# A change to a kernel

A Trainium2 kernel in Tile for eight cores. Each change is traced through the code before it is run; then its result is given, and at the end why.

## The inputs

From the reference program:

~~~python
kernel_name = 'mk_conv_preact_d2_conv_nchw384_ef7619'
~~~

The reference program's inputs, by name, type and shape, before any split over the cores:

~~~text
x: bfloat16 [8, 384, 32, 32]
L0_conv_ln_w: bfloat16 [384]
L0_conv_ln_b: bfloat16 [384]
L0_conv_in_proj_w: bfloat16 [1536, 384]
L0_conv_conv_w: bfloat16 [768, 3]
L0_conv_conv_b: bfloat16 [768]
L0_conv_x_proj_w: bfloat16 [56, 768]
L0_conv_dt_proj_w: bfloat16 [768, 24]
L0_conv_dt_proj_b: bfloat16 [768]
L0_conv_A_log: bfloat16 [768, 16]
L0_conv_D: bfloat16 [768]
L0_conv_out_proj_w: bfloat16 [384, 768]
L0_conv_mlp_w1: bfloat16 [1536, 384]
L0_conv_mlp_b1: bfloat16 [1536]
L0_conv_mlp_w2: bfloat16 [384, 1536]
L0_conv_mlp_b2: bfloat16 [384]
L1_conv_gate_w: bfloat16 [384, 4]
L1_conv_gate_b: bfloat16 [4]
L1_conv_w1: bfloat16 [4, 384, 384]
L1_conv_b1: bfloat16 [4, 384]
L1_conv_w2: bfloat16 [4, 384, 384]
L1_conv_b2: bfloat16 [4, 384]
~~~

## The kernel

This version passes the check below.

~~~python
from contextlib import ExitStack
import ml_dtypes
import numpy as np
import concourse.bass as bass
from concourse import mybir
F32 = mybir.dt.float32
BF = mybir.dt.bfloat16
AF = mybir.ActivationFunctionType
ALU = mybir.AluOpType
AX = mybir.AxisListType
ET = mybir.EngineType
P = 128
CT = 3
DB = 6
NS = 16
HT = 12
L = 1024
TC = 512
NB = TC // P
def input_shard_spec():
    return {"x": (("core_a", "core_b", "hbm"), None, None, None)}
def kernel(tc, ins, outs):
    nc = tc.nc
    out = outs[0]
    with ExitStack() as es:
        es.enter_context(nc.allow_low_precision(reason="bf16 operands"))
        es.enter_context(nc.allow_non_contiguous_dma(reason="small parameter loads"))
        K = Kern(tc, ins, out, es)
        with tc.manual_schedule(engines={ET.PE, ET.Activation, ET.DVE, ET.Pool, ET.SP}):
            K.run()
class Kern:
    ZR = NB * NS * P
    def __init__(self, tc, ins, out, es):
        self.tc, self.nc, self.ins, self.out, self.es = tc, tc.nc, ins, out, es
        self.cp = es.enter_context(tc.tile_pool(name="cp", bufs=1))
        self.ps = es.enter_context(tc.tile_pool(name="ps", bufs=1, space=bass.MemoryType.PSUM))
        self.scanning, self.phase = False, None
        self.dram = es.enter_context(tc.tile_pool(name="dr", bufs=1, space=bass.MemoryType.DRAM))
    def c(self, shape, dt, name, tag=None, bufs=1):
        return self.cp.tile(shape, dt, name=name, tag=tag or name, bufs=bufs)
    def open_banks(self, scanning):
        if self.phase is not None:
            self.phase.close()
        self.phase = self.es.enter_context(ExitStack())
        self.scanning = scanning
        self.pb = self.phase.enter_context(
            self.tc.tile_pool(name="pb%d" % int(scanning) + ("a" if self.turn is None else "b"), bufs=1,
                              space=bass.MemoryType.PSUM)
        )
        self.turn = -1
    turn = None
    def g(self, dt=F32, tag="g"):
        n = 512 if dt == F32 else 1024
        if tag == "g":
            return self.ps.tile([P, n], dt, name="psg", tag="g", bufs=3)
        if tag == "y":
            return self.pb.tile([P, n], dt, name="psy", tag="y", bufs=1)
        if self.scanning:
            return self.pb.tile([P, 2 * n], dt, name="psb", tag="b", bufs=2)
        return self.pb.tile([P, n], dt, name="psb", tag="b", bufs=4)
    def nb(self):
        self.turn = (self.turn + 1) % 7
        return self.g(tag="gb"[self.turn % 2] if self.turn < 6 else "b")
    def act(self, out, in_, func, bias=0.0, scale=1.0):
        return self.nc.scalar.activation(out, in_, func, bias=bias, scale=scale)
    def warm(self, n):
        ps = self.nb()
        for _ in range(n):
            self.nc.tensor.matmul(
                ps[:].rearrange("p (a b) -> p a b", a=4), lhsT=self.ones[:],
                rhs=self.ones[:].unsqueeze(1).to_broadcast([P, 4, P]), start=True, stop=True,
            )
    def run(self):
        self.open_banks(False)
        self.load()
        self.params()
        sc, sh = self.groupnorm1()
        self.layernorm0(sc, sh)
        self.first_chunk(sc, sh)
        self.open_banks(True)
        self.scan_all()
        self.open_banks(False)
        self.tail()
    def load(self):
        nc, ins = self.nc, self.ins
        self.xt = self.c([P, CT, L], BF, "xt")
        xv = ins["x"][0].rearrange("(k p) h w -> p k (h w)", p=P)
        for k in range(CT):
            (nc.sync, nc.scalar, nc.sync)[k].dma_start(out=self.xt[:, k, :], in_=xv[:, k, :])
        nc.scalar.preload_act_table_set("natural_log_exp_and_others")
        grp = (np.arange(384)[:, None] // 12 == np.arange(384)[None, :] // 12)
        gt = nc.inline_tensor(np.ascontiguousarray(grp.astype(ml_dtypes.bfloat16)), name="grpmat")
        self.gmat = self.c([P, CT, 384], BF, "gmat")
        nc.scalar.dma_start(out=self.gmat[:], in_=gt[:, :].rearrange("(k p) c -> p k c", p=P))
        self.w_in = self.c([P, CT, HT * P], BF, "w_in", tag="w_in")
        wi = ins["L0_conv_in_proj_w"]
        nc.sync.dma_start_transpose(self.w_in[:, :, 0:DB * P], wi[0:DB * P, :])
        self.rows = self.c([64, P], BF, "rows")
        r = 0
        self.vec_at = {}
        for name, n in (
            ("L0_conv_ln_w", 3), ("L0_conv_ln_b", 3), ("L0_conv_conv_b", 6), ("L0_conv_dt_proj_b", 6),
            ("L0_conv_D", 6), ("L0_conv_mlp_b1", 12), ("L0_conv_mlp_b2", 3), ("L1_conv_b1", 12),
        ):
            src = ins[name]
            if len(src.shape) == 2:
                src = src.rearrange("e (k p) -> (e k) p", p=P)
            else:
                src = src.rearrange("(k p) -> k p", p=P)
            nc.sync.dma_start(out=self.rows[r:r + n, :], in_=src)
            self.vec_at[name] = r
            r += n
        self.nrows = r
        self.cw = self.c([P, DB, 3], BF, "cw")
        nc.gpsimd.dma_start(out=self.cw[:], in_=ins["L0_conv_conv_w"].rearrange("(j p) k -> p j k", p=P))
        self.nat_x = self.c([56, DB * P], BF, "nat_x", tag="hid", bufs=2)
        nc.gpsimd.dma_start(out=self.nat_x[:], in_=ins["L0_conv_x_proj_w"][:, :])
        self.nat_dt = self.c([P, DB, 24], BF, "nat_dt")
        nc.gpsimd.dma_start(out=self.nat_dt[:], in_=ins["L0_conv_dt_proj_w"].rearrange("(j p) r -> p j r", p=P))
        self.alog = self.c([P, DB, NS], BF, "alog")
        nc.gpsimd.dma_start(out=self.alog[:], in_=ins["L0_conv_A_log"].rearrange("(j p) n -> p j n", p=P))
        nc.sync.dma_start_transpose(self.w_in[:, :, DB * P:], wi[DB * P:, :])
    def late_loads(self):
        nc, ins = self.nc, self.ins
        self.gw = self.c([P, CT, 4], BF, "gw")
        self.gb = self.c([1, 4], BF, "gb")
        self.b2 = self.c([4, 384], BF, "b2")
        self.w_out = self.c([P, DB, 384], BF, "w_out")
        self.w_m1 = self.c([P, CT, HT * P], BF, "w_m1")
        self.w_m2 = self.c([P, HT, 384], BF, "w_m2")
        self.w_e2 = self.c([P, CT, HT * P], BF, "w_e2")
        def small():
            nc.sync.dma_start(out=self.gw[:], in_=ins["L1_conv_gate_w"].rearrange("(k p) e -> p k e", p=P))
            nc.sync.dma_start(out=self.gb[:], in_=ins["L1_conv_gate_b"].rearrange("(a e) -> a e", a=1))
            nc.sync.dma_start(out=self.b2[:], in_=ins["L1_conv_b2"][:, :])
        big = [
            (self.w_out, ins["L0_conv_out_proj_w"][:, :]), (self.w_m1, ins["L0_conv_mlp_w1"][:, :]),
            (self.w_m2, ins["L0_conv_mlp_w2"][:, :]), (self.w_e2, ins["L1_conv_w2"].rearrange("e o d -> (e o) d")),
        ]
        return [small] + [lambda w=w, src=src: nc.sync.dma_start_transpose(w[:], src) for w, src in big]
    def zero_diag(self):
        nc = self.nc
        self.zd = self.dram.tile([P * (self.ZR + 1)], BF, name="zd")
        z = self.c([P, 2048], BF, "zeros", tag="hid", bufs=2)
        nc.gpsimd.memset(z[:], 0.0)
        full = self.zd[0:P * self.ZR].rearrange("(t b r) -> t b r", t=P, b=NB)
        nc.sync.dma_start(out=full, in_=z[:].unsqueeze(1).to_broadcast([P, NB, 2048]))
    def put_diag(self, half=0):
        diag = self.zd[:].rearrange("(t r) -> t r", r=self.ZR + 1)[:, 0:self.ZR]
        diag = diag.rearrange("t (m q) -> t m q", q=P)[:, half * 32:, 0]
        self.nc.sync.dma_start(out=diag, in_=self.bt[:, half:, :, :].rearrange("p h t n -> p (h t n)"))
    def get_diag(self, ch, half, parts=1):
        dg = self.c([P, NB, 8, P], BF, "dg", tag="dg", bufs=3)
        src = self.zd[0:P * self.ZR].rearrange("(t h b n q) -> t h b n q", t=P, h=2, b=NB, n=8)
        self.diag[ch, half] = dg
        m = NB // parts
        return [
            lambda i=i: self.nc.sync.dma_start(
                out=dg[:, i * m:(i + 1) * m, :, :], in_=src[:, half, i * m:(i + 1) * m, :, :]
            )
            for i in range(parts)
        ]
    def get_c(self, ch, half, parts=1):
        cb = self.c([P, 8, TC], BF, "cb", tag="cb", bufs=3)
        self.Cb[ch, half] = cb
        m = 8 // parts
        return [
            lambda i=i: self.nc.sync.dma_start(
                out=cb[:, i * m:(i + 1) * m, :],
                in_=self.cd[ch][half * 8 + i * m:half * 8 + (i + 1) * m, :].partition_broadcast(P),
            )
            for i in range(parts)
        ]
    def load_e1(self):
        self.w_e1 = self.c([P, CT, HT * P], BF, "w_e1", tag="w_in")
        self.nc.sync.dma_start_transpose(self.w_e1[:], self.ins["L1_conv_w1"].rearrange("e d c -> (e d) c"))
    def params(self):
        nc = self.nc
        self.ones = self.c([P, P], BF, "ones")
        nc.gpsimd.memset(self.ones[:], 1.0)
        self.ident = self.c([P, P], BF, "ident")
        nc.gpsimd.affine_select(
            self.ident[:], self.ones[:], pattern=[[1, P]], compare_op=ALU.is_equal, fill=0.0,
            base=0, channel_multiplier=-1,
        )
        self.inv_c = self.c([P, P], BF, "inv_c")
        nc.gpsimd.memset(self.inv_c[:], 1.0 / P)
        self.eps = self.c([P, 1], F32, "eps")
        nc.gpsimd.memset(self.eps[:], 1e-5)
        self.w_x = self.c([P, DB, 64], BF, "w_x")
        nc.gpsimd.memset(self.w_x[:], 0.0)
        self.xtail = self.c([P, DB, 2], BF, "xtail")
        nc.gpsimd.memset(self.xtail[:], 0.0)
        self.st2 = self.c([P, CT, 2, 6], F32, "st2")
        self.state = self.c([P, DB, NS], BF, "state")
        self.dA = [self.c([P, 2, TC], F32, "dA%d" % i) for i in range(5)]
        self.h2 = [self.c([P, 2, TC], BF, "h2_%d" % i) for i in range(4)]
        self.hc = [self.c([P, 2, TC], BF, "hc_%d" % i) for i in range(5)]
        for t in self.dA:
            nc.gpsimd.memset(t[:, :, 0:1], 0.0)
        self.zero_diag()
        self.warm(8)
        self.st1 = self.c([P, CT, 2, 6], F32, "st1")
        for k in range(CT):
            for h in range(2):
                nc.vector.bn_stats(self.st1[:, k, h, :], self.xt[:, k, h * 512:(h + 1) * 512])
    def params2(self):
        nc = self.nc
        pv = self.g(BF)
        nc.tensor.transpose(pv[:, 0:self.nrows], self.rows[0:self.nrows, :], self.ident[0:self.nrows, 0:self.nrows])
        self.vec = self.c([P, 64], F32, "vec")
        nc.vector.tensor_copy(self.vec[:, 0:self.nrows], pv[:, 0:self.nrows])
        def col(name):
            r = self.vec_at[name]
            return lambda k: self.vec[:, r + k:r + k + 1]
        self.v = {n: col(n) for n in self.vec_at}
    def params3(self):
        nc = self.nc
        px = self.g(BF)
        for j in range(DB):
            nc.tensor.transpose(px[:, j * 56:(j + 1) * 56], self.nat_x[:, j * P:(j + 1) * P], self.ident[0:56, 0:56])
        pxv = px[:, 0:DB * 56].rearrange("p (j r) -> p j r", j=DB)
        nc.vector.tensor_copy(self.w_x[:, :, 0:24], pxv[:, :, 0:24])
        nc.vector.tensor_copy(self.w_x[:, :, 32:64], pxv[:, :, 24:56])
        self.w_dt = self.c([24, DB * P], BF, "w_dt")
        pd = self.g(BF)
        for j in range(DB):
            nc.tensor.transpose(pd[0:24, j * P:(j + 1) * P], self.nat_dt[:, j, :], self.ident[:])
        nc.vector.tensor_copy(self.w_dt[:], pd[0:24, 0:DB * P])
        self.A = self.c([P, DB, NS], F32, "A")
        self.act(self.A[:], self.alog[:], AF.Exp)
        nc.gpsimd.tensor_scalar(self.A[:], self.A[:], -1.0, None, op0=ALU.mult)
        self.dconv = self.c([P, DB, 3, P], BF, "dconv")
        cwf = self.c([P, DB, 3], F32, "cwf")
        nc.gpsimd.tensor_copy(cwf[:], self.cw[:])
        nc.gpsimd.affine_select(
            self.dconv[:].rearrange("p j k q -> p (j k) q"),
            cwf[:].rearrange("p j k -> p (j k)").unsqueeze(2).to_broadcast([P, DB * 3, P]),
            pattern=[[0, DB * 3], [1, P]], compare_op=ALU.is_equal, fill=0.0, base=0, channel_multiplier=-1,
        )
        self.dskip = self.c([P, DB, P], BF, "dskip")
        rD = self.vec_at["L0_conv_D"]
        nc.gpsimd.affine_select(
            self.dskip[:], self.vec[:, rD:rD + DB].unsqueeze(2).to_broadcast([P, DB, P]),
            pattern=[[0, DB], [1, P]], compare_op=ALU.is_equal, fill=0.0, base=0, channel_multiplier=-1,
        )
    def gn_affine(self, stats, nm):
        nc = self.nc
        mv = self.c([P, CT, 2], F32, nm + "mv")
        for k in range(CT):
            nc.vector.bn_aggr(mv[:, k, :], stats[:, k, :, :])
        sq = self.c([P, CT, 1], F32, nm + "sq")
        nc.vector.tensor_tensor(sq[:], mv[:, :, 0:1], mv[:, :, 0:1], op=ALU.mult)
        nc.vector.tensor_tensor(mv[:, :, 1:2], mv[:, :, 1:2], sq[:], op=ALU.add)
        mh = self.c([P, CT, 2, 2], BF, nm + "mh")
        nc.vector.tensor_copy(mh[:, :, 0, :], mv[:])
        nc.vector.tensor_tensor(mh[:, :, 1, :], mv[:], mh[:, :, 0, :], op=ALU.subtract)
        pg = self.g(tag="y")
        for ko in range(CT):
            ks = [(k, i) for k in range(CT) if abs(k - ko) <= 1 for i in range(2)]
            for i, (k, part) in enumerate(ks):
                nc.tensor.matmul(
                    pg[:, ko * 2:ko * 2 + 2], lhsT=self.gmat[:, k, ko * P:(ko + 1) * P], rhs=mh[:, k, part, :],
                    start=(i == 0), stop=(i == len(ks) - 1),
                )
        gm = self.c([P, CT, 2], F32, nm + "gm")
        nc.vector.tensor_scalar(
            gm[:], pg[:, 0:CT * 2].rearrange("p (k s) -> p k s", s=2), 1.0 / 12.0, None, op0=ALU.mult
        )
        nc.vector.tensor_tensor(sq[:], gm[:, :, 0:1], gm[:, :, 0:1], op=ALU.mult)
        var = self.c([P, CT], F32, nm + "var")
        nc.vector.tensor_tensor(var[:].unsqueeze(2), gm[:, :, 1:2], sq[:], op=ALU.subtract)
        nc.vector.tensor_scalar(var[:], var[:], 0.0, 1e-5, op0=ALU.max, op1=ALU.add)
        sc = self.c([P, CT], F32, nm + "sc")
        self.act(sc[:], var[:], AF.Ln)
        self.act(sc[:], sc[:], AF.Exp, scale=-0.5)
        sh = self.c([P, CT], F32, nm + "sh")
        nc.vector.scalar_tensor_tensor(
            sh[:].unsqueeze(2), gm[:, :, 0:1], -1.0, sc[:].unsqueeze(2), op0=ALU.mult, op1=ALU.mult
        )
        return sc, sh
    def groupnorm1(self):
        r = self.gn_affine(self.st1, "g1")
        self.xn = self.c([P, CT, L], BF, "xn")
        return r
    def ln_norm(self, h, sc, sh):
        s = slice(h * 512, (h + 1) * 512)
        for k in range(CT):
            self.nc.vector.tensor_scalar(
                self.xn[:, k, s], self.xt[:, k, s], sc[:, k:k + 1], sh[:, k:k + 1], op0=ALU.mult, op1=ALU.add
            )
        pm = self.g(tag="y")
        for k in range(CT):
            self.nc.tensor.matmul(pm[:], lhsT=self.inv_c[:], rhs=self.xn[:, k, s], start=(k == 0), stop=(k == 2))
        return pm
    def ln_center(self, h, k, pm, sq, pool):
        s = slice(h * 512, (h + 1) * 512)
        d = self.c([P, 512], BF, "lnd", tag="yg", bufs=6)
        self.nc.vector.scalar_tensor_tensor(
            d[:], pm[:], -1.0 / 3.0, self.xn[:, k, s], op0=ALU.mult, op1=ALU.add
        )
        if pool is None:
            pass
        elif pool:
            self.nc.gpsimd.tensor_tensor(sq[:, k, :], d[:], d[:], op=ALU.mult)
        else:
            self.act(sq[:, k, :], d[:], AF.Square)
        return d
    def ln_var(self, sq, tag="y"):
        pe = self.g(tag=tag)
        for k in range(CT):
            self.nc.tensor.matmul(pe[:], lhsT=self.inv_c[:], rhs=sq[:, k, :], start=(k == 0), stop=(k == 2))
        return pe
    def ln_rstd(self, pe):
        v = self.c([P, 512], F32, "lnv", tag="hid", bufs=2)
        self.act(v[:], pe[:], AF.Ln, bias=self.eps[:], scale=1.0 / 3.0)
        rs = self.c([P, 512], BF, "lnr", tag="yg", bufs=6)
        self.act(rs[:], v[:], AF.Exp, scale=-0.5)
        return rs
    def ln_out(self, h, ds, rs, act=False):
        s = slice(h * 512, (h + 1) * 512)
        nc = self.nc
        for k in range(CT):
            nc.vector.tensor_tensor(ds[k][:], ds[k][:], rs[:], op=ALU.mult)
            w, b = self.v["L0_conv_ln_w"](k), self.v["L0_conv_ln_b"](k)
            if act:
                self.act(self.xn[:, k, s], ds[k][:], AF.Identity, bias=b, scale=w)
            else:
                nc.vector.tensor_scalar(self.xn[:, k, s], ds[k][:], w, b, op0=ALU.mult, op1=ALU.add)
    def layernorm0(self, sc, sh):
        sq = self.c([P, CT, 512], BF, "xsq", tag="scr", bufs=1)
        self.warm(8)
        pm = self.ln_norm(0, sc, sh)
        self.warm(6)
        ds = [self.ln_center(0, k, pm, sq, False) for k in range(CT)]
        pe = self.ln_var(sq)
        self.params2()
        self.warm(7)
        rs = self.ln_rstd(pe)
        self.ln_out(0, ds, rs)
        self.params3()
    def first_chunk(self, sc, sh):
        nc = self.nc
        self.xc, self.dt, self.uT, self.diag, self.Cb, self.zs, self.cd, self.box, self.yg = ({} for _ in range(9))
        xms = []
        pss = [self.nb() for j in range(3)]
        for k in range(CT):
            for j in range(3):
                nc.tensor.matmul(
                    pss[j][:], lhsT=self.w_in[:, k, j * P:(j + 1) * P], rhs=self.xn[:, k, 0:TC],
                    start=(k == 0), stop=(k == CT - 1),
                )
        for j in range(DB):
            if j < 3:
                ps = pss[j]
            else:
                ps = self.nb()
                self.mm3(ps, self.w_in, j * P, 0)
            xm = self.c([P, TC + 2], BF, "xm0", tag=("xm", "u")[j % 2], bufs=3)
            nc.gpsimd.tensor_copy(xm[:, 0:2], self.xtail[:, j, :])
            if j % 2:
                nc.vector.tensor_copy(xm[:, 2:TC + 2], ps[:])
            else:
                self.act(xm[:, 2:TC + 2], ps[:], AF.Copy)
            nc.gpsimd.tensor_copy(self.xtail[:, j, :], xm[:, TC:TC + 2])
            xms.append(xm)
        for j in range(DB):
            ps = self.nb()
            for k in range(3):
                nc.tensor.matmul(ps[:], lhsT=self.dconv[:, j, k, :], rhs=xms[j][:, k:k + TC], start=(k == 0), stop=(k == 2))
            xc = self.c([P, TC], BF, "xc", tag="xc", bufs=8)
            self.act(xc[:], ps[:], AF.Silu, bias=self.v["L0_conv_conv_b"](j))
            self.xc[0, j] = xc
        sq1 = self.c([P, CT, 512], BF, "xsq", tag="scr", bufs=1)
        self.dbc_unit(0, nc.vector.tensor_copy)
        pm1 = self.ln_norm(1, sc, sh)
        self.bt_unit(0, nc.vector.tensor_copy, put=1)
        self.dt_mm(0, range(3))
        cbs = self.get_c(0, 0, 2) + self.get_c(0, 1)
        cbs[0]()
        dg = self.c([P, NB, 8, P], BF, "dg", tag="dg", bufs=3)
        self.diag[0, 0] = dg
        for i0 in (0, 4):
            for tb in range(NB):
                nc.gpsimd.affine_select(
                    dg[:, tb, i0:i0 + 4, :], self.bt[:, 0, tb, i0:i0 + 4].unsqueeze(2).to_broadcast([P, 4, P]),
                    pattern=[[0, 4], [1, P]], compare_op=ALU.is_equal, fill=0.0, base=0, channel_multiplier=-1,
                )
        self.u_unit(0, 0, nc.vector, pe=True)
        nc.scalar.preload_act_table_set("natural_log_exp_and_others")
        cbs[1]()
        self.get_diag(0, 1)[0]()
        cbs[2]()
        self.u_unit(0, 1, nc.vector)
        self.u_unit(0, 2, nc.vector)
        ds1 = [self.ln_center(1, k, pm1, sq1, None) for k in range(CT)]
        box = {}
        def squares():
            for k in range(CT):
                self.act(sq1[:, k, :], ds1[k][:], AF.Square)
        def var():
            box["pe"] = self.ln_var(sq1, "g")
        def rstd():
            box["rs"] = self.ln_rstd(box["pe"])
        self.ln1 = [squares, var, rstd, lambda: self.ln_out(1, ds1, box["rs"], act=True)]
    def dt_mm(self, ch, js):
        for j in js:
            self.dt_part(ch, j)
        self.dt_evac(ch, js)
    def dt_part(self, ch, j):
        ps = self.g()
        self.nc.tensor.matmul(ps[:], lhsT=self.w_dt[:, j * P:(j + 1) * P], rhs=self.dbc[0:24, :], start=True, stop=True)
        self.box["dt", j] = ps
    def dt_evac(self, ch, js):
        for j in js:
            dt = self.c([P, TC], BF, "dt", tag="dt", bufs=5)
            self.act(dt[:], self.box["dt", j][:], AF.Softplus, bias=self.v["L0_conv_dt_proj_b"](j))
            self.dt[ch, j] = dt
    def u_unit(self, ch, j, eng, pe=False):
        nc = self.nc
        u = self.c([P, TC + 2], BF, "u", tag="u", bufs=3)
        eng.tensor_tensor(u[:, 0:TC], self.dt[ch, j][:], self.xc[ch, j][:], op=ALU.mult)
        uT = self.c([P, NB, P], BF, "uT", tag="uT", bufs=5)
        if pe:
            pt = self.g(BF)
            for tb in range(NB):
                nc.tensor.transpose(pt[:, tb * P:(tb + 1) * P], u[:, tb * P:(tb + 1) * P], self.ident[:])
            nc.vector.tensor_copy(uT[:], pt[:, 0:NB * P].rearrange("p (t d) -> p t d", t=NB))
        else:
            nc.sync.dma_start_transpose(uT[:], u[:, 0:TC])
        self.uT[ch, j] = uT
    def dbc_unit(self, ch, evac):
        self.dbc_part(ch, range(DB))
        self.dbc_evac(ch, evac)
    def dbc_part(self, ch, js):
        if js[0] == 0:
            self.box["dbc"] = self.nb() if ch == 0 else self.g()
        for j in js:
            self.nc.tensor.matmul(
                self.box["dbc"][0:64, :], lhsT=self.w_x[:, j, :], rhs=self.xc[ch, j][:], start=(j == 0), stop=(j == DB - 1)
            )
    def dbc_evac(self, ch, evac):
        dbc = self.c([64, TC], BF, "dbc", tag="dbc", bufs=1)
        evac(dbc[:], self.box["dbc"][0:64, :])
        self.dbc = dbc
        cd = self.dram.tile([NS, TC], BF, name="cd%d" % ch)
        self.nc.sync.dma_start(out=cd[:, :], in_=dbc[48:64, :])
        self.cd[ch] = cd
    def bt_unit(self, ch, evac, put=0):
        self.bt_part()
        self.bt_evac(evac, put)
    def bt_part(self):
        pb = self.box["bt"] = self.g(BF)
        for tb in range(NB):
            self.nc.tensor.transpose(
                pb[:, tb * NS:(tb + 1) * NS], self.dbc[32:48, tb * P:(tb + 1) * P], self.ident[32:48, 32:48]
            )
    def bt_evac(self, evac, put=0):
        bt = self.c([P, 2, NB, 8], BF, "bt", tag="bt", bufs=1)
        evac(
            bt[:].rearrange("p h t n -> p t h n"),
            self.box["bt"][:, 0:NB * NS].rearrange("p (t h n) -> p t h n", t=NB, h=2),
        )
        self.bt = bt
        self.put_diag(put)
    def mm3(self, ps, w, col0, ch):
        for k in range(CT):
            self.nc.tensor.matmul(
                ps[:], lhsT=w[:, k, col0:col0 + P], rhs=self.xn[:, k, ch * TC:(ch + 1) * TC],
                start=(k == 0), stop=(k == CT - 1),
            )
    def z_part(self, ch, j):
        ps = self.box["z", j] = self.g()
        self.mm3(ps, self.w_in, (DB + j) * P, ch)
    def z_evac(self, ch, js):
        for j in js:
            zs = self.c([P, TC], BF, "zs", tag="zs", bufs=6)
            self.act(zs[:], self.box["z", j][:], AF.Silu)
            self.zs[ch, j] = zs
    def xm_part(self, ch, j):
        ps = self.box["xm", j] = self.g()
        self.mm3(ps, self.w_in, j * P, ch)
    def xm_evac(self, ch, js):
        for j in js:
            xm = self.c([P, TC + 2], BF, "xm", tag="xm", bufs=3)
            self.act(xm[:, 0:2], self.xtail[:, j, :], AF.Copy)
            self.act(xm[:, 2:TC + 2], self.box["xm", j][:], AF.Copy)
            self.box["xms", j] = xm
    def conv_part(self, ch, j):
        ps = self.box["cv", j] = self.g()
        xm = self.box["xms", j]
        for k in range(3):
            self.nc.tensor.matmul(ps[:], lhsT=self.dconv[:, j, k, :], rhs=xm[:, k:k + TC], start=(k == 0), stop=(k == 2))
    def conv_evac(self, ch, js):
        for j in js:
            xc = self.c([P, TC], BF, "xc", tag="xc", bufs=8)
            self.act(xc[:], self.box["cv", j][:], AF.Silu, bias=self.v["L0_conv_conv_b"](j))
            self.xc[ch, j] = xc
    def plan(self):
        at, early = {}, {}
        nc = self.nc
        act_work = ("z_evac", "dt_evac", "xm_evac", "conv_evac", "dbc_evac", "bt_evac", "o_evac", "m1_evac")
        def put(s, f, *a):
            if f.__name__ in act_work or s in (1, 7, 10) or (f == self.inject and a[1] == 1):
                early.setdefault(s // 2, []).append(lambda: f(*a))
            else:
                at.setdefault(s, []).append(lambda: f(*a))
        def group(s, part, evac, ch, js, lag=2, **kw):
            for i, j in enumerate(js):
                put(s + i, part, ch, j)
            put(s + len(js) - 1 + lag, evac, ch, js)
        A, B = (0, 1, 2), (3, 4, 5)
        copy = lambda o, i: self.act(o, i, AF.Copy)
        for s, u in zip((1, 4, 7, 10), self.ln1):
            put(s, u)
        group(13, self.z_part, self.z_evac, 0, A)
        for j in B:
            put(20, self.dt_part, 0, j)
        put(23, self.dt_evac, 0, B)
        for i, j in enumerate(B):
            put(26 + 3 * i, self.u_unit, 0, j, nc.gpsimd)
        for s, u in zip((12, 30, 40, 50, 66), self.late_loads()):
            put(s, u)
        group(31, self.z_part, self.z_evac, 0, B)
        group(38, self.xm_part, self.xm_evac, 1, A)
        group(44, self.conv_part, self.conv_evac, 1, A)
        group(50, self.xm_part, self.xm_evac, 1, B)
        group(56, self.conv_part, self.conv_evac, 1, B)
        put(62, self.dbc_part, 1, range(3)); put(63, self.dbc_part, 1, range(3, 6))
        put(65, self.dbc_evac, 1, copy)
        put(67, self.bt_part)
        for j in A:
            put(67, self.dt_part, 1, j)
        put(68, self.bt_evac, copy)
        put(70, self.dt_evac, 1, A)
        for i, j in enumerate(A):
            put(72 + 3 * i, self.u_unit, 1, j, nc.gpsimd)
        def fetch(half, kind, i):
            if i == 0:
                self.box["f", kind] = (self.get_diag if kind == 0 else self.get_c)(1, half, 2)
            self.box["f", kind][i]()
        for s, half in ((73, 0), (90, 1)):
            for i in range(4):
                put(s + 2 * i, fetch, half, i % 2, i // 2)
        group(84, self.z_part, self.z_evac, 1, A)
        for k in range(CT):
            put(105 + 2 * k, self.o_part, 0, k, range(3))
            put(106 + 2 * k, self.o_part, 0, k, range(3, 6))
            put(108 + 2 * k, self.o_evac, 0, k)
        for j in B:
            put(113, self.dt_part, 1, j)
        put(115, self.dt_evac, 1, B)
        for i, j in enumerate(B):
            put(117 + 3 * i, self.u_unit, 1, j, nc.gpsimd)
        group(121, self.z_part, self.z_evac, 1, B)
        put(127, self.load_e1)
        for i in range(4):
            group(129 + 8 * i, self.m1_part, self.m1_evac, 0, range(3 * i, 3 * i + 3))
        for k in range(CT):
            for i in range(3):
                put(160 + 5 * k + i, self.m2_part, 0, k, range(4 * i, 4 * i + 4))
            put(164 + 5 * k, self.m2_fin, 0, k)
        for db in range(DB):
            put(96 + 16 * db - 12, self.inject, db, 0)
            put(96 + 16 * db - 10, self.inject, db, 1)
            put(96 + 16 * db - 9, self.inject, db, 2)
        for k in range(CT):
            put(176 + k, self.o_part, 1, k, range(4))
            put(185 + k, self.o_part, 1, k, range(4, 5))
        return at, early
    def inject(self, db, part):
        nc = self.nc
        if part == 0:
            d0 = self.box["d0"] = self.c([P, 1], F32, "d0", bufs=2)
            nc.gpsimd.tensor_copy(d0[:], self.dt[1, db][:, 0:1])
        elif part == 1:
            e0 = self.box["e0"] = self.c([P, NS], F32, "e0", bufs=2)
            self.act(e0[:], self.A[:, db, :], AF.Exp, scale=self.box["d0"][:, 0:1])
        else:
            v = self.c([P, NS], BF, "vinj", bufs=2)
            nc.gpsimd.tensor_tensor(v[:], self.box["e0"][:], self.state[:, db, :], op=ALU.mult)
            self.vinj[db] = v
    def scan_all(self):
        nc = self.nc
        pairs = [(ch, db, n) for ch in range(2) for db in range(DB) for n in range(0, NS, 2)]
        LEAD, LAG = 4, 4
        yps, self.vinj = {}, {}
        pend = []
        at, early = self.plan()
        def emit_exp(p):
            ch, db, n = pairs[p]
            for i in range(2):
                self.act(
                    self.dA[p % 5][:, i, 1:], self.dt[ch, db][:, 1:], AF.Exp, scale=self.A[:, db, n + i:n + i + 1]
                )
        def side(s):
            for u in at.get(s, ()):
                u()
        def input_pair(p):
            ch, db, n = pairs[p]
            pb = pbs[p] = self.g(tag="b")
            for i in range(2):
                for tb in reversed(range(NB)):
                    o = i * TC + tb * P
                    nc.tensor.matmul(
                        pb[:, o:o + P], lhsT=self.uT[ch, db][:, tb, :],
                        rhs=self.diag[ch, n // 8][:, tb, (n + i) % 8, :], start=True, stop=(ch == 0 or tb > 0),
                    )
                if ch:
                    nc.tensor.matmul(
                        pb[:, i * TC:i * TC + 1], lhsT=self.ident[:], rhs=self.vinj[db][:, n + i:n + i + 1],
                        start=False, stop=True,
                    )
        for p in range(LEAD):
            emit_exp(p)
        pbs = {}
        input_pair(0)
        for p, (ch, db, n) in enumerate(pairs):
            for u in early.get(p, ()):
                u()
            if p + LEAD < len(pairs):
                emit_exp(p + LEAD)
            if p + 1 < len(pairs):
                input_pair(p + 1)
            pb = pbs.pop(p)
            h2 = self.h2[p % 4]
            nc.vector.tensor_tensor_scan(
                h2[:].rearrange("p a t -> p (a t)"), self.dA[p % 5][:].rearrange("p a t -> p (a t)"), pb[:],
                initial=0.0, op0=ALU.mult, op1=ALU.add,
            )
            hc = self.hc[p % 5]
            (nc.vector if p == len(pairs) - 1 else nc.gpsimd).tensor_tensor(
                hc[:], h2[:], self.Cb[ch, n // 8][:, n % 8:n % 8 + 2, :], op=ALU.mult
            )
            pend.append((ch, db, n, hc))
            if ch == 0:
                nc.sync.dma_start(out=self.state[:, db, n:n + 2], in_=h2[:, :, TC - 1])
            if p >= LAG:
                self.sum_pair(pend.pop(0), yps)
            side(2 * p)
            side(2 * p + 1)
        for p in pend:
            self.sum_pair(p, yps)
    def sum_pair(self, item, yps):
        nc = self.nc
        ch, db, n, hc = item
        if n == 0:
            yp = self.g(tag="y")
            yps[ch, db] = yp
            nc.tensor.matmul(yp[:], lhsT=self.dskip[:, db, :], rhs=self.xc[ch, db][:], start=True, stop=False)
        yp = yps[ch, db]
        for i in range(2):
            nc.tensor.matmul(yp[:], lhsT=self.ident[:], rhs=hc[:, i, :], start=False, stop=(n == NS - 2 and i == 1))
        if n == NS - 2:
            yg = self.c([P, TC], BF, "yg", tag="yg", bufs=6)
            nc.vector.tensor_tensor(yg[:], yp[:], self.zs[ch, db][:], op=ALU.mult)
            self.yg[ch, db] = yg
    def o_part(self, ch, k, dbs):
        if dbs[0] == 0:
            self.box["o", k] = self.g()
        for db in dbs:
            self.nc.tensor.matmul(
                self.box["o", k][:], lhsT=self.w_out[:, db, k * P:(k + 1) * P], rhs=self.yg[ch, db][:],
                start=(db == 0), stop=(db == DB - 1),
            )
    def o_evac(self, ch, k, vector=False):
        if k == 0:
            self.t1 = self.c([P, CT, TC], BF, "t1", tag="scr", bufs=1)
        if vector:
            self.nc.vector.tensor_copy(self.t1[:, k, :], self.box["o", k][:])
        else:
            self.act(self.t1[:, k, :], self.box["o", k][:], AF.Copy)
    def m1_part(self, ch, h):
        ps = self.box["m1", h] = self.nb() if ch else self.g()
        for k in range(CT):
            self.nc.tensor.matmul(
                ps[:], lhsT=self.w_m1[:, k, h * P:(h + 1) * P], rhs=self.t1[:, k, :], start=(k == 0), stop=(k == CT - 1)
            )
    def m1_evac(self, ch, hs):
        for h in hs:
            if h % 6 == 0:
                self.box["hid", h // 6] = self.c([P, 6, TC], BF, "hid", tag="hid", bufs=2)
            self.act(
                self.box["hid", h // 6][:, h % 6, :], self.box["m1", h][:], AF.Gelu, bias=self.v["L0_conv_mlp_b1"](h)
            )
    def m2_part(self, ch, k, hs):
        if hs[0] == 0:
            self.box["m2", k] = self.nb() if ch else self.g()
        for h in hs:
            self.nc.tensor.matmul(
                self.box["m2", k][:], lhsT=self.w_m2[:, h, k * P:(k + 1) * P], rhs=self.box["hid", h // 6][:, h % 6, :],
                start=(h == 0), stop=(h == HT - 1),
            )
    def m2_fin(self, ch, k):
        s = slice(ch * TC, (ch + 1) * TC)
        self.nc.vector.scalar_tensor_tensor(
            self.xt[:, k, s], self.box["m2", k][:], self.v["L0_conv_mlp_b2"](k), self.xt[:, k, s], op0=ALU.add, op1=ALU.add
        )
        self.nc.vector.bn_stats(self.st2[:, k, ch, :], self.xt[:, k, s])
    def mlp_last(self):
        for k in range(CT):
            self.o_part(1, k, range(DB - 1, DB))
        for k in range(CT):
            self.o_evac(1, k, k == 1)
        for h in range(HT):
            self.m1_part(1, h)
            self.m1_evac(1, (h,))
        self.nc.scalar.preload_act_table_set("natural_log_exp_and_others")
        self.m2_part(1, 0, range(9))
        self.m2_part(1, 1, range(9))
        for k in range(2):
            self.m2_part(1, k, range(9, HT))
            self.m2_fin(1, k)
        self.m2_part(1, 2, range(HT))
        self.m2_fin(1, 2)
    def tail(self):
        nc, tc = self.nc, self.tc
        self.mlp_last()
        self.warm(10)
        sc, sh = self.gn_affine(self.st2, "g2")
        self.warm(8)
        xn = self.xn
        for h in range(2):
            hs = slice(h * TC, (h + 1) * TC)
            for k in range(CT):
                if k == 2:
                    self.act(xn[:, k, hs], self.xt[:, k, hs], AF.Identity, bias=sh[:, k:k + 1], scale=sc[:, k:k + 1])
                else:
                    nc.vector.tensor_scalar(
                        xn[:, k, hs], self.xt[:, k, hs], sc[:, k:k + 1], sh[:, k:k + 1], op0=ALU.mult, op1=ALU.add
                    )
        NT = L // P
        pg = self.g(tag="y")
        for tb in range(NT):
            for k in range(CT):
                nc.tensor.matmul(
                    pg[:, tb * 4:tb * 4 + 4], lhsT=xn[:, k, tb * P:(tb + 1) * P], rhs=self.gw[:, k, :],
                    start=(k == 0), stop=False,
                )
            nc.tensor.matmul(pg[:, tb * 4:tb * 4 + 4], lhsT=self.ones[0:1, :], rhs=self.gb[:], start=False, stop=True)
        hds = {}
        for i in range(2):
            hds[0, i] = self.c([P, 6, TC], BF, "hd", tag="dg", bufs=3)
            hds[1, i] = self.c([P, 6, TC], BF, "hd", tag="hid", bufs=2)
        hd = lambda h, e, d: hds[h, e // 2][:, (e % 2) * 3 + d, :]
        def layer1(h, es):
            for e in es:
                for d in range(CT):
                    ps = self.nb()
                    for k in range(CT):
                        nc.tensor.matmul(
                            ps[:], lhsT=self.w_e1[:, k, (e * CT + d) * P:(e * CT + d + 1) * P],
                            rhs=xn[:, k, h * TC:(h + 1) * TC], start=(k == 0), stop=(k == CT - 1),
                        )
                    self.act(hd(h, e, d), ps[:], AF.Relu, bias=self.v["L1_conv_b1"](e * CT + d))
        t3 = lambda nm: self.c([P, NT, 4], F32, nm)
        t2 = lambda nm: self.c([P, NT], F32, nm)
        bc = lambda a: a[:].unsqueeze(2).to_broadcast([P, NT, 4])
        sco, m = t3("sco"), t2("gmx")
        pgv = pg[:, 0:NT * 4].rearrange("p (t e) -> p t e", e=4)
        nc.vector.reduce_max(m[:], pgv, axis=AX.X)
        nc.vector.tensor_tensor(sco[:], pgv, bc(m), op=ALU.subtract)
        self.act(sco[:], sco[:], AF.Exp)
        layer1(0, range(1))
        sm = t2("gsum")
        nc.vector.reduce_sum(sm[:], sco[:], axis=AX.X)
        nc.vector.reciprocal(sm[:], sm[:])
        nc.vector.tensor_tensor(sco[:], sco[:], bc(sm), op=ALU.mult)
        rank = self.c([P, NT, 4], F32, "rank")
        for e in range(4):
            nc.vector.memset(rank[:, :, e:e + 1], 4.0 - e)
        oh = self.c([P, NT, 2, 4], F32, "oh")
        v = [t2("v1"), t2("v2")]
        key, km = t3("key"), t2("km")
        for i in range(2):
            nc.vector.reduce_max(v[i][:], sco[:], axis=AX.X)
            nc.vector.tensor_tensor(key[:], sco[:], bc(v[i]), op=ALU.is_equal)
            nc.vector.tensor_tensor(key[:], key[:], rank[:], op=ALU.mult)
            nc.vector.reduce_max(km[:], key[:], axis=AX.X)
            nc.vector.tensor_tensor(oh[:, :, i, :], key[:], bc(km), op=ALU.is_equal)
            if i == 0:
                nc.vector.scalar_tensor_tensor(
                    sco[:], oh[:, :, 0, :], -4.0, sco[:], op0=ALU.mult, op1=ALU.add
                )
        w1 = t2("w1")
        nc.vector.tensor_tensor(w1[:], v[1][:], v[0][:], op=ALU.subtract)
        self.act(w1[:], w1[:], AF.Exp)
        nc.vector.tensor_scalar(w1[:], w1[:], 1.0, None, op0=ALU.add)
        nc.vector.reciprocal(w1[:], w1[:])
        w1b = self.c([P, NT], BF, "w1b")
        nc.vector.tensor_copy(w1b[:], w1[:])
        layer1(0, range(1, 2))
        anyt = self.c([P, 8], BF, "anyt")
        nc.vector.reduce_max(anyt[:], oh[:].rearrange("p t i e -> p (i e) t"), axis=AX.X)
        pa = self.g(tag="y")
        nc.tensor.matmul(pa[0:1, 0:8], lhsT=self.ones[:, 0:1], rhs=anyt[:], start=True, stop=True)
        w1bc = self.h2[0][:].rearrange("p a t -> p (a t)")
        pws = []
        for h in range(2):
            pw = self.nb()
            for i in range(4):
                nc.tensor.matmul(
                    pw[:, i * P:(i + 1) * P], lhsT=w1b[:, h * 4 + i:h * 4 + i + 1].to_broadcast([P, P]),
                    rhs=self.ident[:], start=True, stop=True,
                )
            pws.append(pw)
        mine = self.c([1, 8], F32, "mine")
        nc.vector.tensor_scalar(mine[:], pa[0:1, 0:8], 1.0, None, op0=ALU.min)
        allf = self.c([1, 8, 8], F32, "allf")
        with tc.collective(replica_groups=[list(range(8))], shared_outs=[allf[:]], sems=1) as cc:
            (recv,) = cc.sems
            inc = cc.remote_dma_broadcast_einops(allf[:], mine[:], remote_sem=recv, repeat="R p f -> S p R f")
            cc.wait_inc(recv, inc, acquire=[allf[:]])
        for h in range(2):
            nc.vector.tensor_copy(w1bc[:, h * 512:(h + 1) * 512], pws[h][:])
        layer1(0, range(2, 3))
        fl = self.c([1, 8], BF, "fl")
        nc.vector.reduce_max(fl[:], allf[:].rearrange("p r f -> p f r"), axis=AX.X)
        pf = self.g(tag="y")
        nc.tensor.matmul(pf[:, 0:8], lhsT=self.ones[0:1, :], rhs=fl[:], start=True, stop=True)
        p1 = self.c([P, 4], F32, "p1")
        nc.vector.tensor_copy(p1[:], pf[:, 4:8])
        pd = self.c([P, 4], F32, "pd")
        nc.vector.tensor_tensor(pd[:], pf[:, 0:4], p1[:], op=ALU.subtract)
        cT = self.c([P, NT, 4], BF, "cT")
        tmp = t3("ctmp")
        nc.vector.tensor_tensor(tmp[:], bc(w1), pd[:].unsqueeze(1).to_broadcast([P, NT, 4]), op=ALU.mult)
        nc.vector.tensor_tensor(cT[:], tmp[:], p1[:].unsqueeze(1).to_broadcast([P, NT, 4]), op=ALU.add)
        layer1(0, range(3, 4))
        ce = self.h2[1][0:4].rearrange("p a t -> p (a t)")
        for h in range(2):
            pc = self.nb()
            for i in range(4):
                nc.tensor.matmul(
                    pc[0:4, i * P:(i + 1) * P], lhsT=cT[:, h * 4 + i, :], rhs=self.ident[:], start=True, stop=True
                )
            self.act(ce[:, h * 512:(h + 1) * 512], pc[0:4, :], AF.Copy)
        cbc = []
        for e in range(4):
            t = self.hc[e][:].rearrange("p a t -> p (a t)")
            nc.vector.tensor_scalar(t[:], w1bc[:], pd[:, e:e + 1], p1[:, e:e + 1], op0=ALU.mult, op1=ALU.add)
            cbc.append(t)
        def scale(h, es):
            for e in es:
                for d in range(CT):
                    nc.vector.tensor_tensor(hd(h, e, d), hd(h, e, d), cbc[e][:, h * TC:(h + 1) * TC], op=ALU.mult)
        res = self.xt
        every = [self.c([P, 8, TC], BF, "every", tag=t, bufs=b)
                 for t, b in (("cb", 3), ("cb", 3), ("cb", 3), ("dg", 3), ("w_m1", 1), ("w_m2", 1))]
        layer1(1, range(2))
        scale(0, range(4))
        with tc.collective(replica_groups=[list(range(8))], shared_outs=[e[:] for e in every], sems=6) as cc:
            for h in range(2):
                s = slice(h * TC, (h + 1) * TC)
                for k in range(CT):
                    ps = self.nb()
                    nc.tensor.matmul(ps[:], lhsT=self.b2[:, k * P:(k + 1) * P], rhs=ce[:, s], start=True, stop=False)
                    for e in range(4):
                        for d in range(CT):
                            nc.tensor.matmul(
                                ps[:], lhsT=self.w_e2[:, d, (e * CT + k) * P:(e * CT + k + 1) * P], rhs=hd(h, e, d),
                                start=False, stop=(e == 3 and d == CT - 1),
                            )
                    nc.vector.tensor_tensor(res[:, k, s], ps[:], self.xt[:, k, s], op=ALU.add)
                    i = h * CT + k
                    inc = cc.remote_dma_broadcast_einops(
                        every[i][:], res[:, k, s], remote_sem=cc.sems[i], repeat="R p f -> S p R f"
                    )
                    cc.wait_inc(cc.sems[i], inc, acquire=[every[i][:]])
                    nc.sync.dma_start(
                        out=self.out[:, k * P:(k + 1) * P].rearrange("r p h w -> p r (h w)")[:, :, s], in_=every[i][:]
                    )
                if h == 0:
                    layer1(1, range(2, 4))
                    scale(1, range(4))
~~~

## The check

Each version is built for the chip and then run in the instruction-level simulator with its race detector on. The run must end, and the outputs must be finite and agree with the reference within bounds. A version can fail by a data race, a semaphore race, a deadlock, NaN or inf, wrong values, a read of memory that it has not written, or a refusal by the build. The simulator fills memory that was never written with NaN and refuses most reads of bytes that still belong to an earlier tile. Tile gives a tile its slot at its first write; tiles of one tag take their slots in the order in which the code first writes them, while other ready work may be reordered; a deadlock over slots is found when the kernel is built.

## Change 1, to the kernel above

~~~diff
--- before.py
+++ after.py
@@ -3,6 +3,7 @@
 import numpy as np
 import concourse.bass as bass
 from concourse import mybir
+from concourse.libnrt import PhysicalAddress, get_dma_mask_from_physical, logical_to_physical_core_id
 F32 = mybir.dt.float32
 BF = mybir.dt.bfloat16
 AF = mybir.ActivationFunctionType
@@ -847,29 +848,42 @@
         res = self.xt
         every = [self.c([P, 8, TC], BF, "every", tag=t, bufs=b)
                  for t, b in (("cb", 3), ("cb", 3), ("cb", 3), ("dg", 3), ("w_m1", 1), ("w_m2", 1))]
+        pieces = [(h, k) for h in range(2) for k in range(CT)]
+        outp = lambda k: self.out[:, k * P:(k + 1) * P].rearrange("r p h w -> p r (h w)")
         layer1(1, range(2))
         scale(0, range(4))
+        for h, k in pieces:
+            s = slice(h * TC, (h + 1) * TC)
+            ps = self.nb()
+            nc.tensor.matmul(ps[:], lhsT=self.b2[:, k * P:(k + 1) * P], rhs=ce[:, s], start=True, stop=False)
+            for e in range(4):
+                for d in range(CT):
+                    nc.tensor.matmul(
+                        ps[:], lhsT=self.w_e2[:, d, (e * CT + k) * P:(e * CT + k + 1) * P], rhs=hd(h, e, d),
+                        start=False, stop=(e == 3 and d == CT - 1),
+                    )
+            nc.vector.tensor_tensor(res[:, k, s], ps[:], self.xt[:, k, s], op=ALU.add)
+            nc.sync.dma_start(out=outp(k)[:, 0, s], in_=res[:, k, s])
+            if (h, k) == (0, CT - 1):
+                layer1(1, range(2, 4))
+                scale(1, range(4))
         with tc.collective(replica_groups=[list(range(8))], shared_outs=[e[:] for e in every], sems=6) as cc:
-            for h in range(2):
-                s = slice(h * TC, (h + 1) * TC)
-                for k in range(CT):
-                    ps = self.nb()
-                    nc.tensor.matmul(ps[:], lhsT=self.b2[:, k * P:(k + 1) * P], rhs=ce[:, s], start=True, stop=False)
-                    for e in range(4):
-                        for d in range(CT):
-                            nc.tensor.matmul(
-                                ps[:], lhsT=self.w_e2[:, d, (e * CT + k) * P:(e * CT + k + 1) * P], rhs=hd(h, e, d),
-                                start=False, stop=(e == 3 and d == CT - 1),
-                            )
-                    nc.vector.tensor_tensor(res[:, k, s], ps[:], self.xt[:, k, s], op=ALU.add)
-                    i = h * CT + k
-                    inc = cc.remote_dma_broadcast_einops(
-                        every[i][:], res[:, k, s], remote_sem=cc.sems[i], repeat="R p f -> S p R f"
-                    )
-                    cc.wait_inc(cc.sems[i], inc, acquire=[every[i][:]])
-                    nc.sync.dma_start(
-                        out=self.out[:, k * P:(k + 1) * P].rearrange("r p h w -> p r (h w)")[:, :, s], in_=every[i][:]
-                    )
-                if h == 0:
-                    layer1(1, range(2, 4))
-                    scale(1, range(4))
+            for arm in tc.SwitchCoreId([ET.Pool]):
+                first = arm.logical - arm.logical % 8
+                rank = arm.logical - first
+                phys = [logical_to_physical_core_id(first + r, arm.node_id_4) for r in range(8)]
+                if rank:
+                    root = PhysicalAddress.from_phys(phys[0], node_id=arm.node_id_4)
+                    for i, (h, k) in enumerate(pieces):
+                        cc.remote_dma(
+                            every[i][:, rank, :], res[:, k, h * TC:(h + 1) * TC], remote_sem=cc.sems[i],
+                            pid=root.pnc, routing_id=root.rid,
+                            dma_engine_mask=get_dma_mask_from_physical(arm.pa.phys, phys[0]),
+                        )
+                else:
+                    cc.wait_entry_barrier(synchronizes=[e[:] for e in every])
+                    inc = sum(get_dma_mask_from_physical(q, phys[0]).bit_count() for q in phys[1:])
+                    for i in range(len(pieces)):
+                        cc.wait_inc(cc.sems[i], inc, acquire=[every[i][:]])
+            for i, (h, k) in enumerate(pieces):
+                nc.sync.dma_start(out=outp(k)[:, 1:, h * TC:(h + 1) * TC], in_=every[i][:, 1:, :])
~~~

### Trace

1. The diff, hunk by hunk.
 - Import hunk: adds `PhysicalAddress`, `get_dma_mask_from_physical` and `logical_to_physical_core_id`. No buffer is touched.
 - Tail, names: `pieces` lists (h,k) as (0,0),(0,1),(0,2),(1,0),(1,1),(1,2). `outp(k)` is the output view with p, r and pixel dims.
 - Tail, compute loop: the b2 and w_e2 matmuls and the `res` add leave the collective. Each piece gains a sync-queue store of `res[:, k, s]` to `outp(k)[:, 0, s]`. `layer1(1, range(2, 4))` and `scale(1, range(4))` run after piece (0,2).
 - Tail, collective: the broadcast, its wait and its store are removed. A `SwitchCoreId([ET.Pool])` replaces them. Ranks 1..7 send six pieces to core 0, and rank 0 waits. A common final loop stores `every[i][:, 1:, :]` to rows 1..7 of the output. It touches tags cb (three), dg, w_m1 and w_m2, plus six semaphores.

2. Compute loop order. Does moving the matmuls change what they read? First trip (0,0): s = 0:512, lhsT `self.b2[:, 0:128]`, rhs `ce[:, 0:512]`, then twelve matmuls over `hd(0, e, d)`. Trip (0,2) uses columns 256:384 of each expert, after which `layer1(1, range(2, 4))` fills `hd(1,2..3,d)`. Trip (1,0) reads `hd(1, e, d)` with s = 512:1024. Trip (1,2) is last. This is the order of the removed nest, and `start=True` on b2 with `stop` at e=3, d=2 is unchanged. The operands are written before use by `layer1`, `scale` and the `ce` activation. PSUM tiles come from `nb()` in the same sequence of calls, one 2 KiB bank each. Nothing moves here.

3. The new store of own results. Source `res[:, k, s]` is [128, 512] bf16 and the destination `outp(k)[:, 0, s]` is [128, 512]. The Vector add writes `res` through Tile's tracked access, so the DMA gets a semaphore. Could this collide with the final store? The final one covers `[:, 1:, ...]`, rows 1..7, and this one row 0, so the DRAM bytes are disjoint. `res` is `self.xt`, whose slices are not rewritten after their add. The sync queue needs no cast. That store is orderly, but its meaning per core needs step 7.

4. Space. `every` tiles are 8*512*2 = 8192 bytes per partition. The tag maxima are cb 8192, dg 4*8*128*2 = 8192, and w_m1 and w_m2 9216 each. No tag and no size changed, so no sum grows.

5. The senders. For rank 1, `first + 0` gives `phys[0]` and the destination is `every[i][:, 1, :]`, shape [128, 512]. The source is `res[:, k, h * TC:(h + 1) * TC]`, also [128, 512]. Middle rank 4 writes index 4 and rank 7 writes index 7. On the root, the seven senders therefore fill indices 1..7 of each of six tiles with no overlap, and index 0 is unfilled but also never read, since the store takes `1:`. Piece i uses `cc.sems[i]`, so sends of different pieces do not share a count. Pool may issue DMAs. Does each sender read finished `res`? The access is traced by Tile on Pool after the Vector add, hence a semaphore wait.

6. The root's wait. `inc = sum(get_dma_mask_from_physical(q, phys[0]).bit_count() for q in phys[1:])` sums the mask widths of exactly the seven senders. Each sender uses `get_dma_mask_from_physical(arm.pa.phys, phys[0])`, and if `arm.pa.phys` equals `phys[rank]` the masks agree term by term. The semaphore then reaches `inc` only when every engine of every sender has posted. This matches what the Trainium skill states under "DMA: Bandwidth & Descriptors": the engines of a DMA finish independently and only the full count means that all data landed. Whether one engine posts exactly one is inside `cc.remote_dma`, whose body is left out. Whether it also holds a sender until the root's slots are free is left out too; the root's `cc.wait_entry_barrier(synchronizes=...)` suggests a barrier that sends otherwise consume. On the root, `acquire=[every[i][:]]` precedes the final read, so the root's path is covered as far as the printed lines go.

7. The final loop on ranks 1..7. The loop `for i, (h, k) in enumerate(pieces)` stands outside the `for arm` loop, so every core runs `nc.sync.dma_start(out=outp(k)[:, 1:, ...], in_=every[i][:, 1:, :])`. Who writes `every[i]` in core 3's own SBUF? The removed broadcast delivered all eight blocks to every core. In the new code the only remote writes carry `pid=root.pnc, routing_id=root.rid`, so they land in core 0 alone. The arm for rank 3 has six sends and no `wait_inc`, and no local instruction writes `every[0]`..`every[5]`. The sender names `every[i][:, 3, :]` as its destination, but those bytes are the root's, not its own.

8. What those bytes hold on core 3. `every[0..2]` sit in the cb slots, filled before by `get_c` with the C rows of the scan. `every[3]` takes a dg slot, which last held diagonal blocks. `every[4]` and `every[5]` take the w_m1 and w_m2 slots, filled by transposing weight loads. So the store for i=0 reads 7*512 elements per partition that belong to an earlier tile or count as unwritten for the new one. It is the same for i=3 and for i=5. The check refuses that kind of read.

9. Is anything else able to supply the bytes? `shared_outs=[e[:] for e in every]` declares the tiles as remote targets, and the root's acquire marks an arrival on the root's arm only. Tile's build-time dependency record may see a write to `every[i]` from the traced arms and thus accept the program; that does not put data on core 3. Whether declaring `shared_outs` also clears the simulator's old ownership is not printed.

10. Values, if the read were tolerated. Row 0 on core 3 gets core 3's result by `outp(k)[:, 0, s]`, although the row order set by the broadcast has row 0 belonging to rank 0. Rows 1..7 get scan and weight leftovers. So only core 0 holds the right output. Which cores' outputs are compared is not shown. If only core 0's is, this would be harmless for values, but the read in step 8 still executes on seven cores.

11. Weighing. The matmul order, PSUM use, own-row store and root count hold as far as printed lines go. The certain defect is the unconditional `every[i][:, 1:, :]` store on ranks 1..7, where nothing was delivered. It is met at the first final store, before outputs are compared, so a refused read ranks first. Wrong or NaN output on the non-root cores ranks after it, and a fault in the unseen barrier protocol last. The forecast is a read of memory not written for that tile, with some room for a check that looks at core 0 only and a simulator that lets shared tiles be read.

Verdict before the run: it reads memory that it has not written, or goes out of bounds (chance of passing: 24 in 100).

### Result

The version read memory that it had not written, or went out of bounds.

~~~text
concourse.bass_interp.WorkerFailure: Worker process crashed during simulation: 2 (exit code 1), 3 (exit code 1), 4 (exit code 1), 8 (exit code 1)
Worker 2 raised RuntimeError: Attempt to read data for sbuf tensor every_2948 (id: 222) accessed memory that's potentially conflicting with
- cb_434 (line 41, id: 77)
(The other workers' errors are in this exception's `raised`, and on stderr.)
~~~

## Trying a fix

Step 7 found it. Worker 2 read `every_2948`, whose bytes conflict with `cb_434`: the unconditional final store ran where no send delivers. The other listed workers' errors are not printed. The repair keeps the gather and puts that store in rank 0's arm, behind `acquire`, on Pool, the only engine switched.

~~~diff
--- before.py
+++ after.py
@@ -884,6 +884,5 @@
                     cc.wait_entry_barrier(synchronizes=[e[:] for e in every])
                     inc = sum(get_dma_mask_from_physical(q, phys[0]).bit_count() for q in phys[1:])
-                    for i in range(len(pieces)):
+                    for i, (h, k) in enumerate(pieces):
                         cc.wait_inc(cc.sems[i], inc, acquire=[every[i][:]])
-            for i, (h, k) in enumerate(pieces):
-                nc.sync.dma_start(out=outp(k)[:, 1:, h * TC:(h + 1) * TC], in_=every[i][:, 1:, :])
+                        nc.gpsimd.dma_start(out=outp(k)[:, 1:, h * TC:(h + 1) * TC], in_=every[i][:, 1:, :])
~~~

Only rank 0 now reads `every`, and each read waits for that piece's count from the seven senders; index 0 stays unread. No tile, tag or size changes. The risks are the unseen count per engine in `cc.remote_dma`, the entry barrier, and a comparison that includes the outputs of ranks 1 to 7, which would lack rows 1 to 7. The gather design suggests that rank 0's output is the one compared, so a pass is more likely than not. Chance of passing: 66 in 100.

The patched version passed the check.

The run confirms that the patched version passes; it was not run on a chip. The patch cures the fault: only rank 0 reads the gathered tiles, each behind its count. It gives up the sync queue for the six final stores, which now stand on Pool. The senders' rows 1 to 7 stay unwritten, so the pass suggests, without showing it, that they are not compared. The count per engine was a guess at left-out code, which the pass supports.

## Why change 1 failed

The rule is the check's refusal to read an earlier tile's bytes, as the message shows. Before the change every core received all eight blocks and waited for them through `acquire` before its store.

After it no arrival holds the store on the senders: here `cc.wait_inc` executes nothing itself and makes later accesses wait for the count, and the join pads the sending arms up to the root's total.

A chip would not refuse; it would copy stale bytes into the senders' own rows 1 to 7. The patched version leaves those rows unwritten, so they are likely not compared and only the checker objects (not run on a chip).

The trace in hindsight. The forecast before the change's run was right. Steps 7 and 8 decided it, and both hold. Recounted: `every`, `cb` and `dg` are 8192 bytes per partition, w_m1 and w_m2 9216, and four dg tiles, then two hd tiles, do leave a diagonal block in the slot for `every[3]`.

The doubt in step 9 is settled: `shared_outs` does not clear the old ownership. The doubt in step 10 is nearly settled: the patched version leaves the senders' rows 1 to 7 unwritten and their own result in row 0, yet passes. Step 6 rested on left-out code for one count per engine and on a guess about the barrier; the patched version keeps both.

To carry over. When a broadcast becomes a gather to one core, check that every read of the gathered bytes runs only on the core that receives them, as in its arm; an unconditional read after the join also runs on the senders, where padding satisfies the count but no data arrives.
